# A change to a kernel

A Trainium2 kernel in Tile for eight cores. Each change is traced through the code before it is run; then its result is given, and at the end why.

## The inputs

From the reference program:

~~~python
kernel_name = 'mk_adaln_d1_jaxref_r8_dfd153'
~~~

The reference program's inputs, by name, type and shape, before any split over the cores:

~~~text
L0_attn_hidden_states: bfloat16 [2, 2048, 128]
L0_attn_Wq: bfloat16 [128, 128]
L0_attn_bq: bfloat16 [128]
L0_attn_Wk: bfloat16 [128, 128]
L0_attn_bk: bfloat16 [128]
L0_attn_Wv: bfloat16 [128, 128]
L0_attn_bv: bfloat16 [128]
L0_attn_Wo: bfloat16 [128, 128]
L0_attn_bo: bfloat16 [128]
L0_attn_Wtq: bfloat16 [2, 128]
L0_attn_btq: bfloat16 [2]
L0_attn_Wfq: bfloat16 [128, 2]
L0_attn_bfq: bfloat16 [128]
L0_ffn_router_w: bfloat16 [16, 128]
L0_ffn_bias: bfloat16 [16]
L0_ffn_gate_w: bfloat16 [16, 128, 128]
L0_ffn_up_w: bfloat16 [16, 128, 128]
L0_ffn_down_w: bfloat16 [16, 128, 128]
L0_ffn_sh_gate_w: bfloat16 [128, 256]
L0_ffn_sh_up_w: bfloat16 [128, 256]
L0_ffn_sh_down_w: bfloat16 [256, 128]
L0_c: bfloat16 [2, 128]
L0_wmod: bfloat16 [128, 768]
~~~

## The kernel

This version passes the check below.

~~~python
import numpy as np
import ml_dtypes
import concourse.bass as bass
import concourse.tile as tile
from concourse import mybir
F32 = mybir.dt.float32
BF = mybir.dt.bfloat16
FH = mybir.dt.float16
I32 = mybir.dt.int32
ALU = mybir.AluOpType
ACT = mybir.ActivationFunctionType
AX = mybir.AxisListType
P = 128
NTOK = 2048
CAUSAL = 2.0 ** 40
STEEP = 2.0 ** 60
WEDGE = 2.0 ** -12
L_MIN = 1.0e-28
L_MAX = 1.0e28
POOL_UNITS = (0, 2, 4)
ACT_UNITS = (7, 10, 12, 14, 16)
KEY_STEPS = {4: 2, 6: 3}
POOL_GROUPS = (1, 2, 3, 4, 5, 6, 7, 8)
def input_shard_spec():
    return {
        "L0_attn_hidden_states": ("core_a", None, None),
        "L0_c": ("core_a", None),
    }
def _const_masks():
    p = np.arange(P)
    diff = p[:, None] - p[None, :]
    incl = np.where(diff > 0, -0.5 * CAUSAL, 0.0)
    strict = np.where(diff >= 0, -0.5 * CAUSAL, 0.0)
    return np.concatenate([incl] * 4 + [strict] * 3, axis=1).astype(ml_dtypes.bfloat16)
def _const_sel():
    sel = np.zeros((P, 2, P), np.float32)
    for i in range(2):
        sel[[3 + i, 8 + i, 10 + i], i, :] = 1.0
    return sel.reshape(P, 2 * P).astype(ml_dtypes.bfloat16)
def _const_tri():
    tri = (np.arange(4)[:, None] > np.arange(4)[None, :]).astype(np.float32).reshape(1, 16)
    return np.repeat(tri * -1e-30, P, axis=0).astype(np.float32)
def kernel(tc, ins, outs):
    nc = tc.nc
    V, S, G, T, SY = nc.vector, nc.scalar, nc.gpsimd, nc.tensor, nc.sync
    out = outs[0]
    mk_dram = nc.inline_tensor(_const_masks(), name="cst_mk")
    sel_dram = nc.inline_tensor(_const_sel(), name="cst_sel")
    tri_dram = nc.inline_tensor(_const_tri(), name="cst_tri")
    with (
        tc.tile_pool(name="sb", bufs=1) as sb,
        tc.tile_pool(name="wk", bufs=2) as wk,
        tc.tile_pool(name="ps", bufs=1, space=bass.MemoryType.PSUM) as ps,
    ):
        def st(name, shape, dt=F32):
            return sb.tile(shape, dt, name=name)
        NB = {"S": 3, "D": 2, "c": 2, "m": 1}
        def pt(tag, shape=(P, 512), dt=F32):
            return ps.tile(list(shape), dt, tag=tag, name="ps_" + tag, bufs=NB[tag])
        x_sb = st("x_sb", [P, 4, 4, P], BF)
        xv = ins["L0_attn_hidden_states"][:].rearrange("b (s p r) d -> (b p) s r d", s=4, p=P)
        c_col = st("c_col", [P, 1], BF)
        wmod = st("wmod", [P, 6 * P], BF)
        tq = st("tq", [P, 2], BF)
        SY.dma_start(out=x_sb[:, 0], in_=xv[:, 0])
        SY.dma_start(out=c_col[:], in_=ins["L0_c"][:].rearrange("a d -> d a"))
        SY.dma_start(out=x_sb[:, 1], in_=xv[:, 1])
        SY.dma_start(out=wmod[:], in_=ins["L0_wmod"][:, :])
        SY.dma_start(out=x_sb[:, 2:4], in_=xv[:, 2:4])
        SY.dma_start(out=tq[:], in_=ins["L0_attn_Wtq"][:].rearrange("q d -> d q"))
        Wq = st("Wq", [P, P], BF)
        Wk = st("Wk", [P, P], BF)
        Wv = st("Wv", [P, P], BF)
        Wo = st("Wo", [P, P], BF)
        bcol = st("bcol", [P, 2], BF)
        SY.dma_start(out=Wq[:], in_=ins["L0_attn_Wq"][:, :])
        SY.dma_start(out=Wk[:], in_=ins["L0_attn_Wk"][:, :])
        SY.dma_start(out=Wo[:], in_=ins["L0_attn_Wo"][:, :])
        SY.dma_start(out=Wv[:], in_=ins["L0_attn_Wv"][:, :])
        sel = st("sel", [P, 2, P], BF)
        SY.dma_start(out=sel[:].rearrange("p k q -> p (k q)"), in_=sel_dram[:])
        SY.dma_start(out=bcol[:, 0:1], in_=ins["L0_attn_bq"][:].unsqueeze(1))
        rw = st("rw", [16, P], BF)
        SY.dma_start(out=rw[:], in_=ins["L0_ffn_router_w"][:, :])
        mtab = st("mtab", [P, 7, P], BF)
        SY.dma_start(out=mtab[:].rearrange("p k q -> p (k q)"), in_=mk_dram[:])
        btq = st("btq", [P, 2], BF)
        SY.dma_start(out=btq[:], in_=ins["L0_attn_btq"][:].partition_broadcast(P))
        SY.dma_start(out=bcol[:, 1:2], in_=ins["L0_attn_bv"][:].unsqueeze(1))
        wf_rows = st("wf_rows", [2, P], BF)
        SY.dma_start(out=wf_rows[:], in_=ins["L0_attn_Wfq"][:].rearrange("d q -> q d"))
        bofq = st("bofq", [P, 2, P], BF)
        SY.dma_start(out=bofq[:, 0, :], in_=ins["L0_attn_bo"][:].partition_broadcast(P))
        SY.dma_start(out=bofq[:, 1, :], in_=ins["L0_attn_bfq"][:].partition_broadcast(P))
        ebias = st("ebias", [P, 16], BF)
        SY.dma_start(out=ebias[:], in_=ins["L0_ffn_bias"][:].partition_broadcast(P))
        tri = st("tri", [P, 16])
        SY.dma_start(out=tri[:], in_=tri_dram[:])
        gw = st("gw", [P, 18, P], BF)
        uw = st("uw", [P, 18, P], BF)
        dw = st("dw", [P, 18, P], BF)
        SY.dma_start(out=gw[:, 16:18, :], in_=ins["L0_ffn_sh_gate_w"][:].rearrange("d (e f) -> d e f", e=2))
        SY.dma_start(out=uw[:, 16:18, :], in_=ins["L0_ffn_sh_up_w"][:].rearrange("d (e f) -> d e f", e=2))
        SY.dma_start(out=dw[:, 16:18, :], in_=ins["L0_ffn_sh_down_w"][:].rearrange("(e f) d -> f e d", e=2))
        SY.dma_start(out=gw[:, 0:16, :], in_=ins["L0_ffn_gate_w"][:].rearrange("e d f -> d e f"))
        SY.dma_start(out=uw[:, 0:16, :], in_=ins["L0_ffn_up_w"][:].rearrange("e d f -> d e f"))
        SY.dma_start(out=dw[:, 0:16, :], in_=ins["L0_ffn_down_w"][:].rearrange("e f d -> f e d"))
        order = {mybir.EngineType.PE, mybir.EngineType.Activation, mybir.EngineType.DVE, mybir.EngineType.Pool}
        manual = tc.manual_schedule(engines=order)
        manual.__enter__()
        cc = V.partition_id() % 4
        epsb = st("epsb", [P, 4])
        V.memset(epsb[:], 1e-5)
        eps1 = st("eps1", [P, 1])
        V.tensor_copy(out=eps1[:], in_=epsb[:, bass.ds(cc, 1)])
        ident_t = st("ident_t", [P, P], BF)
        ident = ident_t[:]
        G.memset(ident_t[:], 0.0)
        G.affine_select(out=ident_t[:], in_=ident_t[:], pattern=[[-1, P]], base=0, channel_multiplier=1,
                        compare_op=ALU.not_equal, fill=1.0)
        onesN = st("onesN", [P, P])
        G.memset(onesN[:], 1.0 / NTOK)
        ident_h = st("ident_h", [P, P], FH)
        G.tensor_copy(out=ident_h[:], in_=ident)
        fq = st("fq", [P, 4, 32], BF)
        G.memset(fq[:], 0.0)
        G.memset(fq[:, :, 14:16], 1.0)
        fk = st("fk", [P, 16, 32], BF)
        G.memset(fk[:], 0.0)
        G.memset(fk[:, :, 2:3], 1.0)
        G.memset(fk[:, :, 7:8], 1.0)
        half4 = st("half4", [P, 4])
        G.memset(half4[:], -0.5)
        xf = x_sb[:].rearrange("p s r d -> p (s r) d")
        z = st("z", [P, 16, P], FH)
        def z_slab(s):
            ts_ = slice(4 * s, 4 * s + 4)
            G.tensor_tensor(out=z[:, ts_], in0=xf[:, ts_],
                            in1=xf[:, ts_, P - 1:P].broadcast_to([P, 4, P]), op=ALU.subtract)
        def scale_slab(s):
            ts_ = slice(4 * s, 4 * s + 4)
            G.tensor_tensor(out=z[:, ts_], in0=z[:, ts_], in1=ms[:, ts_, 1:2].broadcast_to([P, 4, P]), op=ALU.mult)
            G.memset(z[:, ts_, P - 1:P], 1.0)
        z_slab(0)
        negI = st("negI", [P, P], BF)
        G.tensor_scalar(out=negI[:], in0=ident, scalar1=-1.0, scalar2=None, op0=ALU.mult)
        fqT = st("fqT", [P, 512], BF)
        G.memset(fqT[:], 0.0)
        fkT = st("fkT", [P, 4, 4, P], BF)
        G.memset(fkT[:], 0.0)
        S.preload_act_table_set("natural_log_exp_and_others")
        ce = st("ce", [P, 1])
        S.activation(out=ce[:], in_=c_col[:], func=ACT.Exp, scale=-1.0)
        bst = st("bst", [P, 16, 6])
        def stats(t0, t1):
            for t in range(t0, t1):
                V.bn_stats(out=bst[:, t], in_=xf[:, t])
        stats(0, 1)
        ce1 = st("ce1", [P, 1])
        V.tensor_scalar(out=ce1[:], in0=ce[:], scalar1=1.0, scalar2=None, op0=ALU.add)
        stats(1, 2)
        V.reciprocal(out=ce1[:], in_=ce1[:])
        stats(2, 3)
        cs = st("cs", [P, 1])
        V.tensor_tensor(out=cs[:], in0=ce1[:], in1=c_col[:], op=ALU.mult)
        stats(3, 4)
        cs2 = st("cs2", [P, 2], BF)
        V.tensor_copy(out=cs2[:, 0:1], in_=cs[:])
        stats(4, 5)
        V.tensor_tensor(out=cs2[:, 1:2], in0=cs[:], in1=cs2[:, 0:1], op=ALU.subtract)
        stats(5, 8)
        xT = st("xT", [P, 4, 4, P], BF)
        def transp(s):
            tp = pt("S" if s < 3 else "D", (P, 4, P), BF)
            for r in range(4):
                T.transpose(tp[:, r], x_sb[:, s, r], ident)
            return tp
        tps = [transp(0), transp(1)]
        modC = pt("m")
        for n, k in enumerate((1, 0, 3, 4)):
            for i in range(2):
                T.matmul(modC[:, n:n + 1], lhsT=wmod[:, k * P:(k + 1) * P], rhs=cs2[:, i:i + 1],
                         start=i == 0, stop=i == 1)
        S.copy(out=xT[:, 0], in_=tps[0][:])
        S.copy(out=xT[:, 1], in_=tps[1][:])
        S.preload_act_table_set("sqrt_and_others")
        mcol = st("mcol", [P, 4])
        V.tensor_copy(out=mcol[:], in_=modC[:, 0:4])
        sa_c = mcol[:, 1:2]
        sb_c = mcol[:, 2:3]
        stats(8, 9)
        ca1_c = st("ca1_c", [P, 1])
        V.tensor_scalar(out=ca1_c[:], in0=mcol[:, 0:1], scalar1=1.0, scalar2=None, op0=ALU.add)
        cb1_c = st("cb1_c", [P, 1])
        V.tensor_scalar(out=cb1_c[:], in0=mcol[:, 3:4], scalar1=1.0, scalar2=None, op0=ALU.add)
        w32 = st("w32", [P, 2])
        V.tensor_scalar(out=w32[:], in0=tq[:], scalar1=ca1_c[:], scalar2=None, op0=ALU.mult)
        tps += [transp(2)]
        mw = pt("m")
        T.matmul(mw[:, 0:2], lhsT=onesN[:], rhs=w32[:], start=True, stop=True)
        tps += [transp(3)]
        modA = pt("c")
        for i in range(2):
            T.matmul(modA[:, 0:384], lhsT=cs2[:, i:i + 1].broadcast_to([P, P]), rhs=wmod[:, 0:384], start=i == 0,
                     stop=False, skip_group_check=True)
            T.matmul(modA[:, 384:512], lhsT=cs2[:, i:i + 1].broadcast_to([P, P]), rhs=wmod[:, 640:768], start=False,
                     stop=i == 1, skip_group_check=True)
        dropM = st("dropM", [P, P])
        G.tensor_scalar(out=dropM[:], in0=ident, scalar1=-1.0 / P, scalar2=None, op0=ALU.add)
        G.memset(dropM[:, P - 1:P], 0.0)
        z_slab(1)
        Wq32 = st("Wq32", [P, P])
        G.tensor_copy(out=Wq32[:], in_=Wq[:])
        z_slab(2)
        ca1_r = st("ca1_r", [P, P])
        S.copy(out=xT[:, 2], in_=tps[2][:])
        S.copy(out=xT[:, 3], in_=tps[3][:])
        S.activation(out=ca1_r[:], in_=modA[:, P:2 * P], func=ACT.Identity, bias=1.0)
        mods = st("mods", [P, 4 * P])
        S.copy(out=mods[:], in_=modA[:])
        gab = st("gab", [P, 2, P])
        mod_g = mods[:, 2 * P:4 * P].rearrange("p (k d) -> p k d", k=2)
        stats(9, 11)
        whl = st("whl", [P, 2, 2], FH)
        V.scalar_tensor_tensor(out=w32[:], in0=mw[:, 0:2], scalar=-float(NTOK) / P, in1=w32[:], op0=ALU.mult,
                               op1=ALU.add)
        stats(11, 12)
        V.tensor_copy(out=whl[:, 0], in_=w32[:])
        stats(12, 13)
        V.tensor_tensor(out=whl[:, 1], in0=w32[:], in1=whl[:, 0], op=ALU.subtract)
        stats(13, 15)
        x_own = st("x_own", [P, 4, P], BF)
        V.tensor_copy(out=x_own[:].unsqueeze(2), in_=x_sb[:, :, bass.ds(cc, 1), :])
        stats(15, 16)
        mq = pt("D", (P, 16, 2, 2))
        for t in range(16):
            T.matmul(mq[:, t], lhsT=xT[:, t // 4, t % 4], rhs=whl[:], start=True, stop=True)
        tpo = pt("c", (P, P + 16), BF)
        T.transpose(tpo[:, 0:P], Wo[:], ident)
        T.transpose(tpo[:, P:P + 16], rw[:], ident[0:16, 0:16])
        WoT = st("WoT", [P, P], BF)
        rwT = st("rwT", [P, 16], BF)
        S.copy(out=WoT[:], in_=tpo[:, 0:P])
        S.activation(out=gab[:], in_=mod_g, func=ACT.Abs, scale=2.0)
        mB = pt("m")
        T.matmul(mB[:, 0:P], lhsT=Wv[:], rhs=WoT[:], start=True, stop=True)
        tq32 = st("tq32", [P, 2])
        G.tensor_copy(out=tq32[:], in_=tq[:])
        bq32 = st("bq32", [P, 1])
        G.tensor_copy(out=bq32[:], in_=bcol[:, 0:1])
        ms = st("ms", [P, 16, 2])
        dm = st("dm", [P, 16])
        vs = st("vs", [P, 16])
        sm = st("sm", [P, 16])
        V.tensor_tensor(out=dm[:], in0=bst[:, :, 1], in1=bst[:, :, 4], op=ALU.subtract)
        V.tensor_tensor(out=vs[:], in0=bst[:, :, 2], in1=bst[:, :, 5], op=ALU.add)
        V.scalar_tensor_tensor(out=dm[:], in0=dm[:], scalar=32.0, in1=dm[:], op0=ALU.mult, op1=ALU.mult)
        G.tensor_tensor(out=sm[:], in0=bst[:, :, 1], in1=bst[:, :, 4], op=ALU.add)
        V.tensor_tensor(out=vs[:], in0=vs[:], in1=dm[:], op=ALU.add)
        G.tensor_scalar(out=ms[:, :, 0], in0=sm[:], scalar1=0.5, scalar2=None, op0=ALU.mult)
        sd = st("sd", [P, 16])
        S.activation(out=sd[:], in_=vs[:], func=ACT.Sqrt, scale=1.0 / P, bias=eps1[:])
        mBs = st("mBs", [P, P])
        S.copy(out=mBs[:], in_=mB[:, 0:P])
        S.copy(out=rwT[:], in_=tpo[:, P:P + 16])
        S.preload_act_table_set("natural_log_exp_and_others")
        wks = st("wks", [P, P])
        wsum = st("wsum", [P, 1])
        mqs = st("mqs", [P, 16, 2])
        V.tensor_reduce(out=mqs[:], in_=mq[:].rearrange("p t i k -> p t k i"), axis=AX.X, op=ALU.add)
        V.scalar_tensor_tensor(out=wks[:], in0=ca1_r[:], scalar=float(P) ** -0.5, in1=Wk[:], op0=ALU.mult,
                               op1=ALU.mult, accum_out=wsum[:])
        V.reciprocal(out=ms[:, :, 1], in_=sd[:])
        qa = st("qa", [P, 16, 2])
        V.tensor_tensor(out=qa[:], in0=mqs[:], in1=ms[:, :, 1:2].broadcast_to([P, 16, 2]), op=ALU.mult)
        V.tensor_scalar(out=wsum[:], in0=wsum[:], scalar1=1.0 / P, scalar2=None, op0=ALU.mult)
        mm = pt("D", (P, 16, 2))
        T.matmul(mm[:], lhsT=onesN[:], rhs=qa[:], start=True, stop=True)
        V.tensor_scalar(out=wks[:], in0=wks[:], scalar1=wsum[:], scalar2=None, op0=ALU.subtract)
        mA = pt("m")
        T.matmul(mA[:, 0:P], lhsT=Wq32[:], rhs=wks[:], start=True, stop=True)
        gsg = st("gsg", [P, 2, P])
        V.tensor_scalar(out=gsg[:], in0=mod_g, scalar1=0.0, scalar2=-0.5, op0=ALU.is_ge, op1=ALU.add)
        lnh = st("lnh", [P, 16])
        t1 = st("t1", [P, P])
        t2 = st("t2", [P, P])
        mso = st("mso", [P, 4, 2])
        V.tensor_copy(out=mso[:].unsqueeze(2),
                      in_=ms[:].rearrange("p (s r) k -> p s r k", s=4)[:, :, bass.ds(cc, 1), :])
        mean = st("mean", [P, 2])
        V.tensor_reduce(out=mean[:], in_=mm[:].rearrange("p t k -> p k t"), axis=AX.X, op=ALU.add)
        nmr = st("nmr", [P, 4])
        G.tensor_tensor(out=nmr[:], in0=mso[:, :, 0], in1=mso[:, :, 1], op=ALU.mult)
        G.tensor_scalar(out=nmr[:], in0=nmr[:], scalar1=-1.0, scalar2=None, op0=ALU.mult)
        F = st("F", [P, 16, 5])
        m4 = st("m4", [P, 16, 4])
        V.tensor_tensor(out=F[:, :, 0:2], in0=qa[:], in1=mean[:].unsqueeze(1).broadcast_to([P, 16, 2]),
                        op=ALU.subtract)
        V.scalar_tensor_tensor(out=m4[:, :, 0:2], in0=F[:, :, 0:2], scalar=-0.5, in1=F[:, :, 0:2], op0=ALU.mult,
                               op1=ALU.mult)
        V.scalar_tensor_tensor(out=F[:, :, 3], in0=F[:, :, 0], scalar=-WEDGE, in1=F[:, :, 1], op0=ALU.mult,
                               op1=ALU.add)
        V.tensor_tensor(out=F[:, :, 2], in0=m4[:, :, 0], in1=m4[:, :, 1], op=ALU.add)
        V.scalar_tensor_tensor(out=F[:, :, 4], in0=F[:, :, 0], scalar=WEDGE, in1=F[:, :, 1], op0=ALU.mult,
                               op1=ALU.add)
        Fo = st("Fo", [P, 4, 5])
        V.tensor_copy(out=Fo[:].unsqueeze(2),
                      in_=F[:].rearrange("p (s r) k -> p s r k", s=4)[:, :, bass.ds(cc, 1), :])
        G.tensor_copy(out=fk[:, :, 0:2], in_=F[:, :, 0:2])
        G.tensor_copy(out=fk[:, :, 14:15], in_=F[:, :, 2:3])
        G.tensor_tensor(out=fk[:, :, 12:14], in0=F[:, :, 0:2], in1=fk[:, :, 0:2], op=ALU.subtract)
        G.tensor_copy(out=fk[:, :, 5:7], in_=F[:, :, 0:2])
        G.tensor_tensor(out=fk[:, :, 15:16], in0=F[:, :, 2:3], in1=fk[:, :, 14:15], op=ALU.subtract)
        fmid = st("fmid", [P, 4, 5])
        V.tensor_copy(out=fq[:, :, 0:5], in_=Fo[:])
        V.tensor_tensor(out=m4[:, :, 2], in0=F[:, :, 0], in1=F[:, :, 1], op=ALU.mult)
        V.tensor_tensor(out=fmid[:], in0=Fo[:], in1=fq[:, :, 0:5], op=ALU.subtract)
        V.tensor_copy(out=fq[:, :, 12:14], in_=Fo[:, :, 0:2])
        V.tensor_copy(out=fq[:, :, 5:10], in_=fmid[:])
        V.tensor_tensor(out=m4[:, :, 3], in0=F[:, :, 2], in1=F[:, :, 2], op=ALU.mult)
        V.tensor_tensor(out=fq[:, :, 10:12], in0=fmid[:, :, 3:5], in1=fq[:, :, 8:10], op=ALU.subtract)
        AT1 = st("AT1", [P, P])
        S.copy(out=AT1[:], in_=mA[:, 0:P])
        gab2 = st("gab2", [P, 2, P])
        ga_r = gab2[:, 0]
        gb_r = gab2[:, 1]
        V.scalar_tensor_tensor(out=gab2[:], in0=gab[:], scalar=0.5, in1=gsg[:], op0=ALU.max, op1=ALU.mult)
        xo = st("xo", [P, 4, P], FH)
        for s in range(4):
            S.activation(out=xo[:, s], in_=x_own[:, s], func=ACT.Identity, scale=mso[:, s, 1:2], bias=nmr[:, s:s + 1])
        AT = st("AT", [P, P], FH)
        S.activation(out=AT[:], in_=mA[:, 0:P], func=ACT.Copy, scale=ca1_c[:])
        n2 = float(NTOK) ** 2
        mg = pt("c")
        T.matmul(mg[:, 1:3], lhsT=sa_c.broadcast_to([P, P]), rhs=tq32[:], start=True, stop=True)
        T.matmul(mg[:, 0:1], lhsT=wks[:], rhs=bq32[:], start=True, stop=False)
        T.matmul(mg[:, 0:1], lhsT=AT1[:], rhs=sa_c, start=False, stop=True)
        g0 = st("g0", [P, 3])
        V.tensor_copy(out=g0[:], in_=mg[:, 0:3])
        scale_slab(0)
        cq = st("cq", [P, 2])
        G.tensor_tensor(out=cq[:], in0=g0[:, 1:3], in1=btq[:], op=ALU.add)
        G.tensor_tensor(out=cq[:], in0=cq[:], in1=mean[:], op=ALU.add)
        qo = st("qo", [P, 4, 2])
        G.tensor_tensor(out=qo[:], in0=Fo[:, :, 0:2], in1=cq[:].unsqueeze(1).broadcast_to([P, 4, 2]), op=ALU.add)
        qs = st("qs", [P, 4, 2])
        G.tensor_tensor(out=qs[:], in0=qo[:], in1=qo[:], op=ALU.mult)
        qn = st("qn", [P, 4])
        G.tensor_tensor(out=qn[:], in0=qs[:, :, 0], in1=qs[:, :, 1], op=ALU.add)
        G.tensor_scalar(out=qn[:], in0=qn[:], scalar1=1e-24, scalar2=None, op0=ALU.max)
        scale_slab(1)
        tpq = pt("D", (32, 512), BF)
        for s in range(4):
            T.transpose(tpq[:, P * s:P * s + P], fq[:, s], ident)
        m4p = pt("m", (P, 16, 4))
        T.matmul(m4p[:], lhsT=onesN[:], rhs=m4[:], start=True, stop=True)
        tpx = pt("S", (P, 4, P), FH)
        for s in range(4):
            T.transpose(tpx[:, s], xo[:, s], ident_h[:])
        cmask = st("cmask", [P, 4, P], BF)
        V.tensor_copy(out=cmask[:], in_=mtab[:, bass.ds(3 - cc, 4), :])
        V.tensor_copy(out=fqT[0:32], in_=tpq[:])
        e4 = st("e4", [P, 4])
        V.tensor_reduce(out=e4[:], in_=m4p[:].rearrange("p t k -> p k t"), axis=AX.X, op=ALU.add)
        xoT = st("xoT", [P, 4, P], FH)
        S.copy(out=xoT[:], in_=tpx[:])
        S.activation(out=lnh[:], in_=ms[:, :, 1], func=ACT.Ln)
        def broadcast(i):
            bp_ = pt("S")
            T.matmul(bp_[:], lhsT=sel[:, i], rhs=fqT[:], start=True, stop=True)
            return bp_
        def key_slab(s):
            tpk = pt("D", (32, 4, P), BF)
            for r in range(4):
                T.transpose(tpk[:, r], fk[:, 4 * s + r], ident)
            return tpk
        bps = [broadcast(0), broadcast(1)]
        tpk = key_slab(0)
        e1 = st("e1", [P, 1])
        V.tensor_tensor(out=e1[:], in0=e4[:, 0:1], in1=e4[:, 1:2], op=ALU.add)
        ed = st("ed", [P, 2])
        V.tensor_tensor(out=ed[:, 0:1], in0=e4[:, 0:1], in1=e4[:, 1:2], op=ALU.subtract)
        vv = st("vv", [P, 1])
        V.tensor_tensor(out=vv[:], in0=e4[:, 2:3], in1=e4[:, 2:3], op=ALU.mult)
        V.scalar_tensor_tensor(out=ed[:, 1:2], in0=ed[:, 0:1], scalar=ed[:, 0:1], in1=e4[:, 3:4], op0=ALU.mult,
                               op1=ALU.add)
        e2s = st("e2s", [P, 1])
        V.tensor_scalar(out=e2s[:], in0=e1[:], scalar1=4.0 * STEEP, scalar2=None, op0=ALU.mult)
        V.tensor_tensor(out=vv[:], in0=vv[:], in1=ed[:, 1:2], op=ALU.add)
        V.tensor_scalar(out=vv[:], in0=vv[:], scalar1=8.0 * n2 / (n2 - 1.0), scalar2=1e-30, op0=ALU.mult, op1=ALU.max)
        ab = st("ab", [P, 2, 512])
        S.copy(out=ab[:, 0], in_=bps[0][:])
        V.tensor_copy(out=fkT[0:32, 0], in_=tpk[:])
        mG = pt("S")
        T.matmul(mG[:], lhsT=AT[:], rhs=xoT[:].rearrange("p s i -> p (s i)"), start=True, stop=True)
        tpk = key_slab(1)
        S.copy(out=ab[:, 1], in_=bps[1][:])
        sdt = st("sdt", [P, 1])
        S.activation(out=sdt[:], in_=vv[:], func=ACT.Ln)
        S.activation(out=sdt[:], in_=sdt[:], func=ACT.Exp, scale=0.5)
        GT = st("GT", [P, 512], FH)
        S.activation(out=GT[:], in_=mG[:], func=ACT.Identity, bias=g0[:, 0:1])
        S.activation(out=qn[:], in_=qn[:], func=ACT.Ln)
        S.activation(out=qn[:], in_=qn[:], func=ACT.Exp, scale=-0.5)
        nthr = st("nthr", [P, 1])
        BT = st("BT", [P, P + 1])
        xc = st("xc", [P, 4, P])
        ebias2 = st("ebias2", [P, 2, 16])
        def output_side():
            yield
            V.scalar_tensor_tensor(out=nthr[:], in0=sdt[:], scalar=-1.25 * STEEP, in1=e2s[:], op0=ALU.mult,
                                   op1=ALU.add)
            V.tensor_copy(out=fkT[0:32, 1], in_=tpk[:])
            G.tensor_scalar(out=t2[:], in0=bofq[:, 1], scalar1=0.1, scalar2=None, op0=ALU.mult)
            G.tensor_tensor(out=t1[:], in0=mods[:, 0:P], in1=bofq[:, 0], op=ALU.add)
            G.tensor_tensor(out=t1[:], in0=t1[:], in1=t2[:], op=ALU.add)
            yield
            cps = pt("m")
            T.matmul(cps[:, 0:P], lhsT=bcol[:, 1:2].broadcast_to([P, P]), rhs=WoT[:], start=True, stop=False)
            T.matmul(cps[:, 0:P], lhsT=sa_c.broadcast_to([P, P]), rhs=mBs[:], start=False, stop=True)
            yield
            crow = st("crow", [P, P])
            V.tensor_tensor(out=crow[:], in0=cps[:, 0:P], in1=t1[:], op=ALU.add)
            BT1 = st("BT1", [P, P])
            V.scalar_tensor_tensor(out=BT1[:], in0=mBs[:], scalar=ca1_c[:], in1=ga_r, op0=ALU.mult, op1=ALU.mult)
            qr = st("qr", [P, 4, 2], BF)
            G.tensor_tensor(out=qr[:], in0=qo[:], in1=qn[:].unsqueeze(2).broadcast_to([P, 4, 2]), op=ALU.mult)
            G.tensor_tensor(out=crow[:], in0=crow[:], in1=ga_r, op=ALU.mult)
            wfr = st("wfr", [2, P], BF)
            V.scalar_tensor_tensor(out=wfr[:], in0=wf_rows[:], scalar=0.1, in1=gab2[0:2, 0], op0=ALU.mult, op1=ALU.mult)
            dg0 = st("dg0", [P, P])
            G.tensor_tensor(out=dg0[:], in0=ca1_r[:], in1=ga_r, op=ALU.mult)
            dg = st("dg", [P, P], FH)
            G.tensor_tensor(out=dg[:], in0=dg0[:], in1=ident, op=ALU.mult)
            yield
            mB2 = pt("m")
            T.matmul(mB2[:, 0:P], lhsT=dropM[:], rhs=BT1[:], start=True, stop=True)
            tpn = pt("c", (2, 4, P), BF)
            for s in range(4):
                T.transpose(tpn[:, s], qr[:, s], ident)
            yield
            S.copy(out=BT[:, 0:P], in_=mB2[:, 0:P])
            V.tensor_copy(out=BT[:, P:P + 1], in_=ident_t[:, P - 1:P])
            qrT = st("qrT", [2, 4, P], BF)
            S.copy(out=qrT[:], in_=tpn[:])
            z_slab(3)
            G.tensor_copy(out=z[:, 8:16, P - 1], in_=sd[:, 8:16])
            xw = st("xw", [P, 4, P])
            G.tensor_tensor(out=xw[:], in0=x_own[:], in1=crow[:].unsqueeze(1).broadcast_to([P, 4, P]), op=ALU.add)
            G.tensor_scalar(out=ebias2[:], in0=ebias[:].unsqueeze(1).broadcast_to([P, 2, 16]), scalar1=2.0, scalar2=None,
                            op0=ALU.mult)
            yield
            yield
            yield
            bp = pt("m", (P, 4, P))
            for s in range(4):
                T.matmul(bp[:, s], lhsT=xoT[:, s], rhs=dg[:], start=True, stop=False)
                T.matmul(bp[:, s], lhsT=qrT[:, s], rhs=wfr[:], start=False, stop=True)
            yield
            V.tensor_tensor(out=xc[:], in0=xw[:], in1=bp[:], op=ALU.add)
        def groups(h):
            g = []
            for s in range(2 * h + 2):
                if s <= 2 * h:
                    g += [(s, (0, 1), 0, 256), (s, (2, 3), 0, 256)]
                else:
                    g += [(s, (0, 1, 2, 3), P, P)]
            return g
        def scores(h, grp):
            s, rr, q0, w = grp
            n = len(rr)
            qs_ = slice(256 * h + q0, 256 * h + q0 + w)
            diag = s >= 2 * h
            dp = pt("D", (P, n, w))
            sp = pt("S", (P, n, w))
            for k, r in enumerate(rr):
                T.matmul(dp[:, k], lhsT=fkT[:, s, r], rhs=fqT[:, qs_], start=k == 0,
                         stop=(k == n - 1 and not diag), skip_group_check=True)
            for k, r in enumerate(rr):
                T.matmul(sp[:, k], lhsT=xT[:, s, r], rhs=GT[:, qs_], start=k == 0, stop=False, skip_group_check=True)
            if diag:
                T.matmul(dp[:, :, 0:P], lhsT=ident, rhs=cmask[:, rr[0]:rr[-1] + 1], start=False, stop=True,
                         skip_group_check=True)
            return dp, sp
        m1s = {}
        def ahead(i):
            h, (s, rr, q0, w) = seq[i]
            qs_ = slice(256 * h + q0, 256 * h + q0 + w)
            m1 = m1s[i] = wk.tile([P, len(rr), w], BF, tag="m1", name="m1", bufs=5)
            if i in POOL_GROUPS:
                for k in range(1, len(rr), 2):
                    G.tensor_scalar(out=m1[:, k], in0=ab[:, 0, qs_], scalar1=F[:, 4 * s + rr[k], 3:4], scalar2=STEEP,
                                    op0=ALU.is_gt, op1=ALU.mult)
        def wedge(i):
            h, (s, rr, q0, w) = seq[i]
            n = len(rr)
            qs_ = slice(256 * h + q0, 256 * h + q0 + w)
            m1 = m1s.pop(i)
            m2 = wk.tile([P, n, w], BF, tag="m2", name="m2", bufs=3)
            for k, r in enumerate(rr):
                if k % 2 == 0 or i not in POOL_GROUPS:
                    V.tensor_scalar(out=m1[:, k], in0=ab[:, 0, qs_], scalar1=F[:, 4 * s + r, 3:4], scalar2=STEEP,
                                    op0=ALU.is_gt, op1=ALU.mult)
            for k, r in enumerate(rr):
                V.scalar_tensor_tensor(out=m2[:, k], in0=ab[:, 1, qs_], scalar=F[:, 4 * s + r, 4:5], in1=m1[:, k],
                                       op0=ALU.is_lt, op1=ALU.mult)
            return m2
        def distance(grp, dp):
            s, rr, q0, w = grp
            rl_ = wk.tile([P, len(rr), w], BF, tag="rl", name="rl", bufs=3)
            S.activation(out=rl_[:], in_=dp[:], func=ACT.Relu, scale=-2.0 * STEEP, bias=nthr[:])
            return rl_
        def penal(sp, rl_, m2):
            T.matmul(sp[:], lhsT=negI[:], rhs=m2[:], start=False, stop=False, skip_group_check=True)
            T.matmul(sp[:], lhsT=negI[:], rhs=rl_[:], start=False, stop=True, skip_group_check=True)
        def weights(grp, sp):
            s, rr, q0, w = grp
            ex = wk.tile([P, len(rr), w], BF, tag="ex", name="ex", bufs=3)
            for k, r in enumerate(rr):
                t = 4 * s + r
                S.activation(out=ex[:, k], in_=sp[:, k], func=ACT.Exp, scale=ms[:, t, 1:2],
                             bias=lnh[:, t:t + 1] if s >= 2 else 0.0)
            return ex
        def values(grp, ex, ctx, first, last):
            s, rr, q0, w = grp
            for k, r in enumerate(rr):
                T.matmul(ctx[:, q0:256], lhsT=z[:, 4 * s + r], rhs=ex[:, k], start=first and k == 0,
                         stop=last and k == len(rr) - 1)
        ctxs = st("ctxs", [P, 2, 256])
        def advance(gen, n=1):
            for _ in range(n):
                if gen is not None:
                    next(gen, None)
        x1 = st("x1", [P, 4, P])
        lsum = st("lsum", [P, 4])
        h2T = st("h2T", [P, 512], FH)
        cmT = st("cmT", [16, 512], BF)
        cbc = st("cbc", [P, 2, 16, 256], BF)
        scr = nc.dram_tensor("cmb_scr", [2, 16, 256], BF)
        def post(h):
            sl = slice(2 * h, 2 * h + 2)
            cols = slice(256 * h, 256 * h + 256)
            def tt(name, shape, dt=F32):
                return wk.tile(shape, dt, name=name, tag=name, bufs=2)
            ap = pt("m", (P, 2, P + 1))
            for i in range(2):
                T.matmul(ap[:, i], lhsT=ctxs[:, h, P * i:P * i + P], rhs=BT[:], start=i == 0, stop=i == 1,
                         skip_group_check=True)
            yield
            rl = tt("rl2", [P, 2])
            V.reciprocal(out=rl[:], in_=ap[:, :, P])
            for i in range(2):
                V.scalar_tensor_tensor(out=x1[:, 2 * h + i], in0=ap[:, i, 0:P], scalar=rl[:, i:i + 1],
                                       in1=xc[:, 2 * h + i], op0=ALU.mult, op1=ALU.add)
            G.tensor_copy(out=lsum[:, sl], in_=rl[:])
            b2 = tt("b2", [P, 2, 6])
            mv2 = tt("mv2", [P, 2, 2])
            for i in range(2):
                V.bn_stats(out=b2[:, i], in_=x1[:, 2 * h + i])
            for i in range(2):
                V.bn_aggr(out=mv2[:, i], in_=b2[:, i])
            rs2 = tt("rs2", [P, 2])
            if h == 0:
                S.activation(out=rs2[:], in_=mv2[:, :, 1], func=ACT.Ln, bias=eps1[:])
                S.activation(out=rs2[:], in_=rs2[:], func=ACT.Exp, scale=-0.5)
            else:
                V.tensor_scalar(out=rs2[:], in0=mv2[:, :, 1], scalar1=1e-5, scalar2=None, op0=ALU.add)
                G.tensor_tensor(out=rs2[:], in0=rs2[:], in1=half4[:, 0:2], op=ALU.pow)
            yield
            xh2 = tt("xh2", [P, 2, P], FH)
            for i in range(2):
                V.tensor_scalar(out=xh2[:, i], in0=x1[:, 2 * h + i], scalar1=mv2[:, i, 0:1], scalar2=rs2[:, i:i + 1],
                                op0=ALU.subtract, op1=ALU.mult)
            yield
            tp2 = pt("m", (P, 2, P), FH)
            for i in range(2):
                T.transpose(tp2[:, i], xh2[:, i], ident_h[:])
            yield
            V.tensor_scalar(out=h2T[:, cols], in0=tp2[:].rearrange("p s i -> p (s i)"), scalar1=cb1_c[:],
                            scalar2=sb_c, op0=ALU.mult, op1=ALU.add)
            yield
            mr = pt("m", (P, 2, 16))
            for i in range(2):
                c0 = 256 * h + P * i
                T.matmul(mr[:, i], lhsT=h2T[:, c0:c0 + P], rhs=rwT[:], start=True, stop=True)
            yield
            sc = tt("sc", [P, 2, 16])
            ss = tt("ss", [P, 2, 16])
            if h == 0:
                S.activation(out=sc[:], in_=mr[:], func=ACT.Exp, scale=-1.0)
                V.tensor_scalar(out=sc[:], in0=sc[:], scalar1=1.0, scalar2=0.5, op0=ALU.add, op1=ALU.mult)
                V.reciprocal(out=sc[:], in_=sc[:])
                V.tensor_tensor(out=ss[:], in0=sc[:], in1=ebias2[:], op=ALU.add)
            else:
                S.activation(out=sc[:], in_=mr[:], func=ACT.Tanh, scale=0.5)
                V.scalar_tensor_tensor(out=ss[:], in0=sc[:], scalar=1.0, in1=ebias2[:], op0=ALU.add, op1=ALU.add)
            s2 = ss[:].rearrange("p s (q k) -> p (s q) k", k=2)
            hi = tt("hi", [P, 16])
            lo = tt("lo", [P, 16])
            V.tensor_tensor(out=hi[:], in0=s2[:, :, 0], in1=s2[:, :, 1], op=ALU.max)
            V.tensor_tensor(out=lo[:], in0=s2[:, :, 0], in1=s2[:, :, 1], op=ALU.min)
            yield
            h2v = hi[:].rearrange("p (g k) -> p g k", k=2)
            l2v = lo[:].rearrange("p (g k) -> p g k", k=2)
            gs = tt("gs", [P, 8])
            hs = tt("hs", [P, 8])
            V.tensor_tensor(out=hs[:], in0=h2v[:, :, 0], in1=h2v[:, :, 1], op=ALU.add)
            V.tensor_tensor(out=lo[:], in0=lo[:], in1=hi[:], op=ALU.add)
            if h:
                V.tensor_scalar(out=sc[:], in0=sc[:], scalar1=1.0, scalar2=None, op0=ALU.add)
            V.tensor_tensor(out=gs[:], in0=l2v[:, :, 0], in1=l2v[:, :, 1], op=ALU.max)
            V.tensor_scalar(out=ss[:], in0=ss[:], scalar1=2.0, scalar2=None, op0=ALU.add)
            V.tensor_tensor(out=gs[:], in0=gs[:], in1=hs[:], op=ALU.max)
            yield
            gv = gs[:].rearrange("p (s g) -> p s g", s=2)
            gt = tt("gt", [P, 2, 16])
            g4 = gt[:].rearrange("p s (a b) -> p s a b", a=4)
            V.tensor_tensor(out=g4, in0=gv.unsqueeze(2).broadcast_to([P, 2, 4, 4]),
                            in1=gv.unsqueeze(3).broadcast_to([P, 2, 4, 4]), op=ALU.subtract)
            V.tensor_tensor(out=gt[:], in0=gt[:], in1=tri[:].unsqueeze(1).broadcast_to([P, 2, 16]), op=ALU.is_gt)
            rk = tt("rk", [P, 8])
            V.tensor_reduce(out=rk[:], in_=gt[:].rearrange("p s (a b) -> p (s a) b", a=4), axis=AX.X, op=ALU.add)
            yield
            mk = tt("mk", [P, 2, 16])
            V.scalar_tensor_tensor(out=mk[:].rearrange("p s (g k) -> p (s g) k", k=4),
                                   in0=rk[:].unsqueeze(2).broadcast_to([P, 8, 4]), scalar=1.5,
                                   in1=ss[:].rearrange("p s (g k) -> p (s g) k", k=4), op0=ALU.is_lt, op1=ALU.mult)
            top = tops[h]
            for i in range(2):
                V.max(out=top[:, i], in_=mk[:, i])
            V.memset(top[:, :, 4:8], 3.0e38)
            yield
            mr2 = tt("mr2", [P, 2, 16])
            for i in range(2):
                V.match_replace(out=mr2[:, i], in_to_replace=top[:, i], in_values=mk[:, i], imm_value=-3.0e38)
            gsel = tt("gsel", [P, 2, 16])
            tw = tt("tw", [P, 2])
            for i in range(2):
                V.scalar_tensor_tensor(out=gsel[:, i], in0=mr2[:, i], scalar=-1.0e38, in1=sc[:, i], op0=ALU.is_lt,
                                       op1=ALU.mult, accum_out=tw[:, i:i + 1])
            V.tensor_scalar(out=tw[:], in0=tw[:], scalar1=2e-20, scalar2=None, op0=ALU.add)
            V.reciprocal(out=tw[:], in_=tw[:])
            cmb = tt("cmb", [P, 2, 16], BF)
            V.scalar_tensor_tensor(out=cmb[:], in0=gsel[:], scalar=2.5, in1=tw[:].unsqueeze(2).broadcast_to([P, 2, 16]),
                                   op0=ALU.mult, op1=ALU.mult)
            yield
            tpc = pt("m", (16, 2, P), BF)
            for i in range(2):
                T.transpose(tpc[:, i], cmb[:, i], ident)
            yield
            V.tensor_copy(out=cmT[:, cols], in_=tpc[:].rearrange("e s i -> e (s i)"))
            SY.dma_start(out=scr[h], in_=cmT[:, cols])
            for q in range(2):
                SY.dma_start(out=cbc[:, h, 8 * q:8 * q + 8, :].rearrange("p e t -> p (e t)"),
                             in_=scr[h, 8 * q:8 * q + 8, :].rearrange("e t -> (e t)").partition_broadcast(P))
        tops = [st("top%d" % q, [P, 2, 8]) for q in range(2)]
        mine = st("mine", [P, 4, P], BF)
        units = [(h, k) for h in range(2) for k in [8] + list(range(8))]
        hid = {}
        yps = {}
        ups = {}
        def up_half(n):
            h, k = units[n]
            tsl = slice(256 * h, 256 * h + 256)
            hp = pt("D", (P, 2, 256))
            up = pt("S", (P, 2, 256))
            for j in range(2):
                T.matmul(hp[:, j], lhsT=gw[:, 2 * k + j], rhs=h2T[:, tsl], start=True, stop=True)
            for j in range(2):
                T.matmul(up[:, j], lhsT=uw[:, 2 * k + j], rhs=h2T[:, tsl], start=True, stop=True)
            ups[n] = hp, up
        def gate(n):
            hp, up = ups.pop(n)
            sl_ = wk.tile([P, 2, 256], BF, tag="sl", name="sl", bufs=4)
            S.activation(out=sl_[:], in_=hp[:], func=ACT.Silu)
            g1 = wk.tile([P, 2, 256], BF, tag="g1", name="g1", bufs=12)
            if n in ACT_UNITS + POOL_UNITS:
                uc = wk.tile([P, 2, 256], BF, tag="uc", name="uc", bufs=4)
                S.copy(out=uc[:], in_=up[:])
                (G if n in POOL_UNITS else V).tensor_tensor(out=g1[:], in0=uc[:], in1=sl_[:], op=ALU.mult)
            else:
                V.tensor_tensor(out=g1[:], in0=up[:], in1=sl_[:], op=ALU.mult)
            hid[n] = g1
        pool_units = ((0, 1, 2, 3, 4, 5, 6), ())
        def combine(n):
            h, k = units[n]
            if k == 8:
                return
            g2 = wk.tile([P, 2, 256], BF, tag="g2", name="g2", bufs=6)
            E = G if k in pool_units[h] else V
            E.tensor_tensor(out=g2[:], in0=hid[n][:], in1=cbc[:, h, 2 * k:2 * k + 2, :], op=ALU.mult)
            hid[n] = g2
        def down(n):
            h, k = units[n]
            if k == 8:
                yps[h] = pt("c", (P, 2, P))
            yp = yps[h]
            g = hid.pop(n)
            for j in range(2):
                for i in range(2):
                    T.matmul(yp[:, i], lhsT=g[:, j, P * i:P * i + P], rhs=dw[:, 2 * k + j],
                             start=(k == 8 and j == 0 and i == 0), stop=(k == 7 and j == 1),
                             skip_group_check=True)
            if k == 7:
                yg = wk.tile([P, 2, P], F32, tag="yg", name="yg", bufs=2)
                V.tensor_tensor(out=yg[:], in0=yp[:], in1=gb_r.unsqueeze(1).broadcast_to([P, 2, P]), op=ALU.mult)
                V.tensor_tensor(out=mine[:, 2 * h:2 * h + 2], in0=yg[:], in1=x1[:, 2 * h:2 * h + 2], op=ALU.add)
        every = [st("every%d" % q, [P, 8, P], BF) for q in range(4)]
        ov = out.rearrange("a (s p c) d -> p a s c d", s=4, p=P)
        def exchange(h):
            ev = [every[2 * h], every[2 * h + 1]]
            with tc.collective(replica_groups=[list(range(8))], shared_outs=[e[:] for e in ev], sems=1) as col:
                (recv,) = col.sems
                inc = 0
                for i in range(2):
                    inc += col.remote_dma_broadcast_einops(ev[i][:], mine[:, 2 * h + i], remote_sem=recv,
                                                           repeat="R p d -> S p R d")
                col.wait_inc(recv, inc, acquire=[e[:] for e in ev])
            for i in range(2):
                for a in range(2):
                    SY.dma_start(out=ov[:, a, 2 * h + i], in_=ev[i][:, 4 * a:4 * a + 4])
        seq = [(0, g) for g in groups(0)] + [(1, g) for g in groups(1)]
        nA = len(groups(0))
        NG = len(seq)
        ctx, dps, sps, m2s, exs = {}, {}, {}, {}, {}
        posts = None
        side = None
        def attention_step(i):
            advance(side)
            if i < NG + 2:
                advance(posts)
            if i == 0:
                ahead(0)
                ahead(1)
            if i + 2 < NG:
                ahead(i + 2)
            if i in KEY_STEPS:
                tpk_ = key_slab(KEY_STEPS[i])
            if 0 <= i - 3 < NG:
                h, g = seq[i - 3]
                first = i - 3 in (0, nA)
                last = i - 3 in (nA - 1, NG - 1)
                if first:
                    ctx[h] = pt("c", (P, 256))
                values(g, exs.pop(i - 3), ctx[h], first, last)
            if i < NG:
                h, g = seq[i]
                dps[i], sps[i] = scores(h, g)
                m2s[i] = wedge(i)
            if i in KEY_STEPS:
                V.tensor_copy(out=fkT[0:32, KEY_STEPS[i]], in_=tpk_[:])
            advance(side)
            if 0 <= i - 1 < NG:
                rl_ = distance(seq[i - 1][1], dps.pop(i - 1))
                penal(sps[i - 1], rl_, m2s.pop(i - 1))
            if i < NG + 1:
                advance(posts)
            if 0 <= i - 2 < NG:
                exs[i - 2] = weights(seq[i - 2][1], sps.pop(i - 2))
            if i - 3 in (nA - 1, NG - 1):
                h = seq[i - 3][0]
                (V.tensor_copy if h else S.copy)(out=ctxs[:, h], in_=ctx[h][:])
        side = output_side()
        for i in range(NG + 3):
            if i == nA + 3:
                posts = post(0)
            attention_step(i)
            if i == NG + 1:
                S.preload_act_table_set("silu_and_others")
            if i > NG:
                up_half(i - NG - 1)
        advance(posts, 2)
        postb = post(1)
        advance(postb, 2)
        gate(0)
        gate(1)
        lag = 8
        before = {4: 1, 5: 1, 12: 1}
        after = {2: 1, 3: 1, 4: 1, 5: 1, 6: 2, 7: 1, 8: 1, 12: 1}
        for n in range(2, 18 + lag):
            if n < 18:
                up_half(n)
                advance(postb, before.get(n, 0))
                gate(n)
            advance(postb, after.get(n, 0))
            if 0 <= n - 6 < 9:
                combine(n - 6)
            if 0 <= n - lag < 9:
                down(n - lag)
            if n - lag == 8:
                exchange(0)
            if n > 16 and n - 8 < 18:
                combine(n - 8)
                down(n - 8)
        manual.__exit__(None, None, None)
        exchange(1)
~~~

## The check

Each version is built for the chip and then run in the instruction-level simulator with its race detector on. The run must end, and the outputs must be finite and agree with the reference within bounds. A version can fail by a data race, a semaphore race, a deadlock, NaN or inf, wrong values, a read of memory that it has not written, or a refusal by the build. The simulator fills memory that was never written with NaN and refuses most reads of bytes that still belong to an earlier tile. Tile gives a tile its slot at its first write; tiles of one tag take their slots in the order in which the code first writes them, while other ready work may be reordered; a deadlock over slots is found when the kernel is built. The race detector takes semaphore waits and drains, with what follows from them, as order. Queue order serves between TensorE's matmuls and transposes, except in the row-tile case below; on another engine it does not order a compute instruction's write after an earlier compute instruction's read, whatever the distance. It also counts as data races, when nothing orders them, two engines on one PSUM bank and 32-partition quadrant, reads included; two matmuls from different row tiles of one tiling mode into one bank and quadrant; and two Pool instructions in which different Q7 cores both read or both write the same 16 partitions, the cores being counted from each operand's start partition. A wait on an engine's compute instruction covers its earlier compute instructions. Most reads of SBUF or PSUM bytes last written under another tensor's name are refused, padding included.

## Change 1, to the kernel above

~~~diff
--- before.py
+++ after.py
@@ -414,48 +414,48 @@
             G.tensor_scalar(out=t2[:], in0=bofq[:, 1], scalar1=0.1, scalar2=None, op0=ALU.mult)
             G.tensor_tensor(out=t1[:], in0=mods[:, 0:P], in1=bofq[:, 0], op=ALU.add)
             G.tensor_tensor(out=t1[:], in0=t1[:], in1=t2[:], op=ALU.add)
+            BT1 = st("BT1", [P, P])
+            V.scalar_tensor_tensor(out=BT1[:], in0=mBs[:], scalar=ca1_c[:], in1=ga_r, op0=ALU.mult, op1=ALU.mult)
             yield
             cps = pt("m")
             T.matmul(cps[:, 0:P], lhsT=bcol[:, 1:2].broadcast_to([P, P]), rhs=WoT[:], start=True, stop=False)
             T.matmul(cps[:, 0:P], lhsT=sa_c.broadcast_to([P, P]), rhs=mBs[:], start=False, stop=True)
-            yield
-            crow = st("crow", [P, P])
-            V.tensor_tensor(out=crow[:], in0=cps[:, 0:P], in1=t1[:], op=ALU.add)
-            BT1 = st("BT1", [P, P])
-            V.scalar_tensor_tensor(out=BT1[:], in0=mBs[:], scalar=ca1_c[:], in1=ga_r, op0=ALU.mult, op1=ALU.mult)
+            T.matmul(cps[:, P:2 * P], lhsT=dropM[:], rhs=BT1[:], start=True, stop=True)
+            yield
             qr = st("qr", [P, 4, 2], BF)
             G.tensor_tensor(out=qr[:], in0=qo[:], in1=qn[:].unsqueeze(2).broadcast_to([P, 4, 2]), op=ALU.mult)
-            G.tensor_tensor(out=crow[:], in0=crow[:], in1=ga_r, op=ALU.mult)
-            wfr = st("wfr", [2, P], BF)
-            V.scalar_tensor_tensor(out=wfr[:], in0=wf_rows[:], scalar=0.1, in1=gab2[0:2, 0], op0=ALU.mult, op1=ALU.mult)
             dg0 = st("dg0", [P, P])
             G.tensor_tensor(out=dg0[:], in0=ca1_r[:], in1=ga_r, op=ALU.mult)
             dg = st("dg", [P, P], FH)
             G.tensor_tensor(out=dg[:], in0=dg0[:], in1=ident, op=ALU.mult)
             yield
-            mB2 = pt("m")
-            T.matmul(mB2[:, 0:P], lhsT=dropM[:], rhs=BT1[:], start=True, stop=True)
+            yield
+            crow = st("crow", [P, P])
+            V.tensor_tensor(out=crow[:], in0=cps[:, 0:P], in1=t1[:], op=ALU.add)
+            V.tensor_copy(out=BT[:, 0:P], in_=cps[:, P:2 * P])
+            V.tensor_copy(out=BT[:, P:P + 1], in_=ident_t[:, P - 1:P])
+            wfr = st("wfr", [2, P], BF)
+            V.scalar_tensor_tensor(out=wfr[:], in0=wf_rows[:], scalar=0.1, in1=gab2[0:2, 0], op0=ALU.mult, op1=ALU.mult)
+            G.tensor_tensor(out=crow[:], in0=crow[:], in1=ga_r, op=ALU.mult)
+            yield
             tpn = pt("c", (2, 4, P), BF)
             for s in range(4):
                 T.transpose(tpn[:, s], qr[:, s], ident)
-            yield
-            S.copy(out=BT[:, 0:P], in_=mB2[:, 0:P])
-            V.tensor_copy(out=BT[:, P:P + 1], in_=ident_t[:, P - 1:P])
+            xw = st("xw", [P, 4, P])
+            G.tensor_tensor(out=xw[:], in0=x_own[:], in1=crow[:].unsqueeze(1).broadcast_to([P, 4, P]), op=ALU.add)
+            z_slab(3)
+            G.tensor_copy(out=z[:, 8:16, P - 1], in_=sd[:, 8:16])
+            G.tensor_scalar(out=ebias2[:], in0=ebias[:].unsqueeze(1).broadcast_to([P, 2, 16]), scalar1=2.0, scalar2=None,
+                            op0=ALU.mult)
+            yield
             qrT = st("qrT", [2, 4, P], BF)
             S.copy(out=qrT[:], in_=tpn[:])
-            z_slab(3)
-            G.tensor_copy(out=z[:, 8:16, P - 1], in_=sd[:, 8:16])
-            xw = st("xw", [P, 4, P])
-            G.tensor_tensor(out=xw[:], in0=x_own[:], in1=crow[:].unsqueeze(1).broadcast_to([P, 4, P]), op=ALU.add)
-            G.tensor_scalar(out=ebias2[:], in0=ebias[:].unsqueeze(1).broadcast_to([P, 2, 16]), scalar1=2.0, scalar2=None,
-                            op0=ALU.mult)
-            yield
-            yield
             yield
             bp = pt("m", (P, 4, P))
             for s in range(4):
                 T.matmul(bp[:, s], lhsT=xoT[:, s], rhs=dg[:], start=True, stop=False)
                 T.matmul(bp[:, s], lhsT=qrT[:, s], rhs=wfr[:], start=False, stop=True)
+            yield
             yield
             V.tensor_tensor(out=xc[:], in0=xw[:], in1=bp[:], op=ALU.add)
         def groups(h):
@@ -560,12 +560,9 @@
             for i in range(2):
                 V.bn_aggr(out=mv2[:, i], in_=b2[:, i])
             rs2 = tt("rs2", [P, 2])
-            if h == 0:
-                S.activation(out=rs2[:], in_=mv2[:, :, 1], func=ACT.Ln, bias=eps1[:])
-                S.activation(out=rs2[:], in_=rs2[:], func=ACT.Exp, scale=-0.5)
-            else:
-                V.tensor_scalar(out=rs2[:], in0=mv2[:, :, 1], scalar1=1e-5, scalar2=None, op0=ALU.add)
-                G.tensor_tensor(out=rs2[:], in0=rs2[:], in1=half4[:, 0:2], op=ALU.pow)
+            V.tensor_scalar(out=rs2[:], in0=mv2[:, :, 1], scalar1=1e-5, scalar2=None, op0=ALU.add)
+            G.tensor_tensor(out=rs2[:], in0=rs2[:], in1=half4[:, 0:2], op=ALU.pow)
+            yield
             yield
             xh2 = tt("xh2", [P, 2, P], FH)
             for i in range(2):
@@ -588,18 +585,19 @@
             ss = tt("ss", [P, 2, 16])
             if h == 0:
                 S.activation(out=sc[:], in_=mr[:], func=ACT.Exp, scale=-1.0)
+                yield
                 V.tensor_scalar(out=sc[:], in0=sc[:], scalar1=1.0, scalar2=0.5, op0=ALU.add, op1=ALU.mult)
                 V.reciprocal(out=sc[:], in_=sc[:])
                 V.tensor_tensor(out=ss[:], in0=sc[:], in1=ebias2[:], op=ALU.add)
             else:
                 S.activation(out=sc[:], in_=mr[:], func=ACT.Tanh, scale=0.5)
+                yield
                 V.scalar_tensor_tensor(out=ss[:], in0=sc[:], scalar=1.0, in1=ebias2[:], op0=ALU.add, op1=ALU.add)
             s2 = ss[:].rearrange("p s (q k) -> p (s q) k", k=2)
             hi = tt("hi", [P, 16])
             lo = tt("lo", [P, 16])
             V.tensor_tensor(out=hi[:], in0=s2[:, :, 0], in1=s2[:, :, 1], op=ALU.max)
             V.tensor_tensor(out=lo[:], in0=s2[:, :, 0], in1=s2[:, :, 1], op=ALU.min)
-            yield
             h2v = hi[:].rearrange("p (g k) -> p g k", k=2)
             l2v = lo[:].rearrange("p (g k) -> p g k", k=2)
             gs = tt("gs", [P, 8])
@@ -753,7 +751,7 @@
             if 0 <= i - 1 < NG:
                 rl_ = distance(seq[i - 1][1], dps.pop(i - 1))
                 penal(sps[i - 1], rl_, m2s.pop(i - 1))
-            if i < NG + 1:
+            if i < NG + 2:
                 advance(posts)
             if 0 <= i - 2 < NG:
                 exs[i - 2] = weights(seq[i - 2][1], sps.pop(i - 2))
@@ -771,16 +769,18 @@
                 up_half(i - NG - 1)
         advance(posts, 2)
         postb = post(1)
-        advance(postb, 2)
+        advance(postb, 3)
         gate(0)
         gate(1)
         lag = 8
         before = {4: 1, 5: 1, 12: 1}
-        after = {2: 1, 3: 1, 4: 1, 5: 1, 6: 2, 7: 1, 8: 1, 12: 1}
+        after = {2: 1, 3: 0, 4: 1, 5: 1, 6: 1, 7: 1, 8: 1, 12: 1}
         for n in range(2, 18 + lag):
             if n < 18:
                 up_half(n)
                 advance(postb, before.get(n, 0))
+                if n == 5:
+                    advance(postb)
                 gate(n)
             advance(postb, after.get(n, 0))
             if 0 <= n - 6 < 9:
~~~

### Trace

1. The diff, in order.
 - `output_side`, first part: `BT1` moves up to the segment with `nthr`. The `dropM` product leaves its own "m" tile and goes to `cps[:, P:2 * P]`.
 - Second part: `crow` and `wfr` move later, and `BT[:, 0:P]` is copied by V instead of S. `tpn` ("c") moves later, with `xw`, `z_slab(3)`, the `z` column and `ebias2` beside it. `qrT` follows one segment later, and an empty yield sits between `bp` and `xc`.
 - `post`, `rs2`: both halves use V add and G `pow`, and one yield is added.
 - `post`, `sc`: a yield follows the activation, and the yield after `lo` goes.
 - `attention_step`: the second `advance(posts)` runs for `i < NG + 2`.
 - Tail: `advance(postb, 3)`, `after[3]` 0, `after[6]` 1, and one more advance at n == 5.

2. Step counts. `groups(0)` gives 2 + 1 = 3, so nA = 3. `groups(1)` gives 2 + 2 + 2 + 1 = 7, so NG = 10, and i runs 0..12. `side` advances twice a step.

3. Schedule of `side`:
 - advance 1 (i=0): nothing; 2 (i=0, middle): `nthr`, `fkT[0:32, 1]`, `t1`, `BT1`
 - 3 (i=1): the `cps` matmuls; 4: `qr`, `dg`
 - 5 (i=2): empty; 6: `crow`, `BT`, `wfr`
 - 7 (i=3): `tpn`, `xw`, `z_slab(3)`, `ebias2`; 8: `qrT`
 - 9 (i=4): `bp`; 10: empty
 - 11 (i=5): `xc`

4. Does `BT1` at advance 2 read something not yet produced? It reads `mBs` (S copy, before the loop), `ca1_c` and `ga_r` = `gab2[:, 0]`, which V writes before `g0`. All three precede it in the trace, and its reader, the third `cps` matmul, comes at advance 3.

5. Does the third matmul, `start=True`, damage the sum in `cps[:, 0:P]`? It clears the written-bits of the whole 2 KiB bank on all four quadrants, since the output covers 128 partitions. By the Trainium skill's PSUM page only bits are cleared, not data, and the first group has already issued its `stop=True` matmul. Nothing accumulates into columns 0..127 afterwards. The new group is one matmul and overwrites columns 128..255. 256 fp32 are 1 KiB of a 2 KiB bank, so both sums stand.

6. Readers of `cps`: `crow` and the `BT` copy, both on V at advance 6. No second engine reads the bank, and the matmuls come earlier as a tracked dependency. The V copy moves fp32 PSUM to fp32 SBUF, which is legal, with one PSUM input each in `crow` and the copy. `BT[:, P:P + 1]` is still filled from `ident_t`. `BT` is first read in `post(0)` at i=6.

7. Tag "m", one slot: can an old tile be read after a new one's first write? The order is `m4p` (read by `e4` before the loop), `cps` (written i=1, last read i=2), `bp` (written i=4, read i=5), `ap` (written i=6). The empty yields move `xc` to i=5, while `post(0)` starts at nA + 3 = 6. Each last read is traced before the next first write, with one step to spare at the tightest place.

8. Tag "c", two slots: `modA` 0, `tpo` 1, `mg` 0, `tpn` 1, `ctx[0]` 0, `ctx[1]` 1. `tpn` is now first written at the start of i=3, just ahead of `ctx[0]` in the same step. `ctx[0]` needs `mg` free, and `g0` read it before the loop. `ctx[1]`, at i=6, needs `tpn` free, and `qrT` reads it at i=3. There is no circular wait.

9. Other moved producers. `bp` at i=4 needs `dg` (advance 4), `wfr` (6) and `qrT` (8). `xw` reads `crow` after G multiplied it by `ga_r` at advance 6. `z` slab 2 is first used by group 7 at step 10 and slab 3 by group 9 at step 12; the `z` column is set at i=3, after `z_slab(3)`. `scale_slab(0)` and `scale_slab(1)` do not touch tiles 8..15. `ebias2` is first read at i=10. `xc` is first read at the second `posts` advance, i=6.

10. `rs2` for h == 0: V computes var + 1e-5 in SBUF, and G raises it to `half4` = -0.5, shape [P, 2] on both sides. That is the same quantity as exp(-0.5 ln(var + eps)). `half4` is filled at the start by G, and no operand is in PSUM.

11. Segments of `post`: 1 `ap`, 2 `rl`..`rs2`, 3 empty, 4 `xh2`, 5 `tp2`, 6 `h2T`, 7 `mr`, 8 `sc` activation, 9 `ss` to `gs`, 10 `gt`, 11 `mk`, 12 `cmb`, 13 `tpc`, 14 the DMAs. Fourteen advances are needed.

12. Is `post(0)` driven to its end? Steps 6..11 give two advances each, 12 in all, and `advance(posts, 2)` gives 14, so the `cbc[:, 0]` loads are issued. `h2T[:, 0:256]` is written at advance 6 (i=8), while `up_half(0)` runs at i=11. The Exp of segment 8 falls at i=9, before the silu preload after step 11. The last `weights` Exp is also inside step 11.

13. `post(1)`: 3 before the loop; n=2 gives 4 (`xh2`); n=3 none; n=4 gives 5 and 6; n=5 gives 7, 8 (Tanh, before `gate(5)`), then 9; n=6 gives 10; n=7, 11; n=8, 12; n=12 gives 13 before and 14 after. The sum is exactly 14. `up_half(9)` is the first `up_half` to read `h2T[:, 256:512]`, written at n=4. `combine(10)`, the first reader of `cbc[:, 1]`, comes at n=18, after n=12.

14. "m" inside `post`: `ap` is read in 2, `tp2` in 6, `mr` in 8, `tpc` in 14, each before the next is written. `tpc` of half 0 is read before `post(1)` starts. The S read of `mr` in segment 8 has no V neighbour on that bank.

15. Removing the yield after `lo` only joins V operations that already ran in that order. `ss` and `sc` are rewritten in place after their readers, as tracked same-tile dependencies. `hi`, `lo`, `gs` and `hs` have two slots for two uses. No name is new and no tile grows, so space is unchanged.

16. Weighing: no count runs short, no single-slot tile overlaps its successor, and no operand is illegal. The riskiest new access is the `start=True` matmul into the bank that still holds the unread `cps[:, 0:P]`; it closes because that group's `mBs` matmul carries `stop=True` and the clear touches bits alone. The forecast is that the version passes.

Verdict before the run: it passes the check (chance of passing: 93 in 100).

### Result

The version passed the check.

## Why change 1 passed

A near version read memory that it had not written, or went out of bounds:

~~~text
concourse.bass_interp.WorkerFailure: Worker process crashed during simulation: 1 (exit code 1), 2 (exit code 1), 3 (exit code 1), 4 (exit code 1), 5 (exit code 1), 6 (exit code 1), 7 (exit code 1), 8 (exit code 1)
Worker 1 raised RuntimeError: Attempt to read data for sbuf tensor cbc_472 (id: 108) accessed memory that's uninitialized
(The other workers' errors are in this exception's `raised`, and on stderr.)
~~~

From that version to this one:

~~~diff
--- before.py
+++ after.py
@@ -752,5 +752,5 @@
                 rl_ = distance(seq[i - 1][1], dps.pop(i - 1))
                 penal(sps[i - 1], rl_, m2s.pop(i - 1))
-            if i < NG + 1:
+            if i < NG + 2:
                 advance(posts)
             if 0 <= i - 2 < NG:
@@ -774,6 +774,6 @@
         gate(1)
         lag = 8
-        before = {4: 1, 5: 1, 13: 1}
-        after = {2: 1, 3: 0, 4: 1, 5: 1, 6: 1, 7: 1, 8: 1, 13: 1}
+        before = {4: 1, 5: 1, 12: 1}
+        after = {2: 1, 3: 0, 4: 1, 5: 1, 6: 1, 7: 1, 8: 1, 12: 1}
         for n in range(2, 18 + lag):
             if n < 18:
~~~

The easiest break was the length of `post(0)`. The change adds a yield after the `pow`, adds one after the `sc` activation and drops one after `lo`, so the generator has 14 segments instead of 13. The last one issues the `SY.dma_start` into `cbc[:, h, ...]`.

The first `advance(posts)` in `attention_step` runs for i = 6 to 11, which is 6. The second, under `if i < NG + 2`, also gives 6. `advance(posts, 2)` brings the total to 14. The loads are therefore issued before `combine(1)` reads `cbc[:, 0, ...]` at n = 7.

In the near version `if i < NG + 1` stops the second call at i = 10: 6 + 5 + 2 = 13. That stops after the `tpc` transposes, so half 0 of `cbc` is never loaded. The message says exactly that: a read of "sbuf tensor cbc_472" that is "uninitialized". It does not name the reader; `combine` on half 0 is the likely one. The rule that decides comes from the code's count and the message. The other differing hunk moves two advances of `postb` from n = 13 to n = 12 and still sums to 14, ahead of `combine(10)` at n = 18.

The merged `cps` bank also holds: the Trainium skill says a first matmul clears written-bits and leaves data, and the first group had ended.

The trace in hindsight. The forecast was right. Steps 11 and 12 decided it: 14 segments against 12 advances in the loop plus 2 after it. Step 13 does the same sum for `post(1)`, and that also recounts to 14. Step 16 named the `cps` bank as the riskiest access, while the near version's failure lay in the advance count that step 12 had already closed. The pass settles the doubts of steps 5 and 8, the second group in the `cps` bank in the simulator and the order in tag "c" when the kernel is built; no chip run is given.

To carry over. When yields are added to or removed from a generator that is driven by a fixed number of `next` calls, recount its segments against every advance, down to the last segment, and check that its writes are issued before their first reader.
